# A change to a kernel

A Trainium2 kernel in raw Bass. Each change is traced through the code before it is run; then its result is given, and at the end why.

## The inputs

The reference program's inputs, by name, type and shape:

~~~text
L0_attn_x: float32 [1, 1024, 256]
L0_attn_Wq: float32 [16, 256, 16]
L0_attn_bq: float32 [16, 16]
L0_attn_Wk: float32 [16, 256, 16]
L0_attn_bk: float32 [16, 16]
L0_attn_Wv: float32 [16, 256, 16]
L0_attn_bv: float32 [16, 16]
L0_attn_Wo: float32 [256, 256]
L0_attn_bo: float32 [256]
L0_ffn_router_w: float32 [32, 256]
L0_ffn_router_b: float32 [32]
L0_ffn_gate_w: float32 [32, 192, 256]
L0_ffn_up_w: float32 [32, 192, 256]
L0_ffn_down_w: float32 [32, 256, 192]
L0_ffn_shared_gate_w: float32 [192, 256]
L0_ffn_shared_up_w: float32 [192, 256]
L0_ffn_shared_down_w: float32 [256, 192]
L1_attn_wq: float32 [256, 256]
L1_attn_wk: float32 [256, 256]
L1_attn_wv: float32 [256, 256]
L1_attn_wo: float32 [256, 256]
L1_ffn_w_norm: float32 [256]
L1_ffn_w_router: float32 [256, 32]
L1_ffn_w_gate: float32 [32, 256, 176]
L1_ffn_w_up: float32 [32, 256, 176]
L1_ffn_w_down: float32 [32, 176, 256]
L1_ffn_sw_gate: float32 [256, 704]
L1_ffn_sw_up: float32 [256, 704]
L1_ffn_sw_down: float32 [704, 256]
L1_ffn_w_shared_gate: float32 [256, 1]
~~~

## The kernel

This version passes the check below. Parts that the changes do not touch are left out, as marked.

~~~python
import numpy as np
import concourse.bass as bass
from concourse import mybir
from contextlib import ExitStack
F32 = mybir.dt.float32
BF16 = mybir.dt.bfloat16
I32 = mybir.dt.int32
U32 = mybir.dt.uint32
ALU = mybir.AluOpType
ACT = mybir.ActivationFunctionType
AX = mybir.AxisListType
P = 128
T = 1024
NT = T // P
D = 256
KD = D // P
H = 16
DH = D // H
HG = 4
NG = H // HG
CH = 512
NC = T // CH
TPC = CH // P
E = 32
K = 4
# ... lines 26 to 29 left out
SKIP = float(1 << 20)
# ... lines 31 to 36 left out
HM = H // KD
NPROD = 7
KQ = NPROD * DH
NSH = 2
KX = KQ + NSH
GP = HG * DH
INTER = (192, 176)
SHARED = (192, 704)
HALF = P // 2
FULL = 1
SFULL = tuple(w // P for w in SHARED)
UPC = 2 * FULL + 1
EW = KD * UPC * P + D
SHARED_AT = (0, NC * (SFULL[0] + 1))
TILES = (64, 32)
E0 = (0, TILES[0])
NR = (E, E + 1)
# ... lines 54 to 64 stand in the diff
def exp_steps():
    out = [(0, b) for b in range(TPC)]
    for b in range(TPC):
        out += [(1, b), (1, TPC + b)]
    return out
STEPS = exp_steps()
NSTEP = len(STEPS)
# ... lines 72 to 83 left out
RB = 3
# ... lines 85 to 88 left out
def schedule():
    rest = [("max", 0, u) for u in range(CHUNK_UNITS[0], NMAX)] + [("rows", 0, 1)]
    out = [("max", 0, u) for u in range(CHUNK_UNITS[0])] + [("rows", 0, 0)] + rest[:OWN_AHEAD]
    rest = rest[OWN_AHEAD:]
    last = NG * NSTEP
    for st in range(last + 2):
# ... lines 95 to 107 left out
        if g + 1 < NG:
            for c in range(NC):
                if s == ROWS_AT[c]:
                    more.append(("rows", g + 1, c))
# ... lines 112 to 115 left out
        for p in range(2):
            if st < last:
# ... lines 118 to 125 left out
UNITS = [x for x in SCHEDULE if x[0] in ("max", "rows", "turn")]
UNIT_NO = {x: n for n, x in enumerate(UNITS)}
EMPTIED = [sum(y[0] != "rows" for y in UNITS[:n + 1]) for n in range(len(UNITS))]
ROWS_DONE = [sum(y[0] == "rows" for y in UNITS[:n + 1]) for n in range(len(UNITS))]
# ... lines 130 to 134 left out
         ("attention1", TPC), ("output1", NT), ("experts1", NT), ("sum1", NT))
SCALED = {name: n + 1 for n, (name, _) in enumerate(NORMS)}
NORMED = {name: sum(t for _, t in NORMS[:n]) for n, (name, _) in enumerate(NORMS)}
# ... lines 138 to 143 stand in the diff
    def __init__(self, eng, sem):
        self.eng, self.sem, self.n = eng, sem, 0
    def step(self, ins):
        self.n += 1
        ins.then_inc(self.sem, 1)
    def wait(self, back=0):
        self.eng.wait_ge(self.sem, self.n - back)
    def link(self, ins):
        self.step(ins)
        self.wait()
def build(nc, a, out):
    ctx = ExitStack()
    with ctx:
        sems = {}
        def S(name):
            if name not in sems:
                sems[name] = ctx.enter_context(nc.semaphore(name))
            return sems[name]
# ... lines 162 to 174 left out
        def sb(name, shape, dt=F32):
            return ctx.enter_context(nc.sbuf_tensor(name, shape, dt))
        token_rows = [nc.dram_tensor(f"token_rows{L}", (T, W), F32).ap() for L in range(2)]
# ... lines 178 to 181 left out
        hb = sb("hb", [P, NT, D])
# ... lines 183 to 185 left out
        before = sb("before", [P, P], BF16)
# ... lines 187 to 196 left out
        w_qkv = sb("w_qkv", [P, 3, KD, D])
        w_o = sb("w_o", [P, KD, D])
        bias_qkv = sb("bias_qkv", [P, 3, KD])
# ... lines 200 to 202 left out
        V = sb("V", [P, NT, H, 32])
        w_sgu = sb("w_sgu", [P, KD, 2 * SHARED[1]])
        w_sdn = sb("w_sdn", [P, SFULL[1] + 1, D])
        w_rt = sb("w_rt", [P, KD, E + 1])
        b_rt = sb("b_rt", [P, E])
        w_nm = sb("w_nm", [P, D])
        QA = sb("QA", [P, H, T], BF16)
        KA = sb("KA", [P, H, T], BF16)
        X = sb("X", [P, 10240])
# ... lines 212 to 214 left out
        parts_first = X[:, 7168:10240].bitcast(BF16).rearrange("p (j r t) -> p j r t", j=2, r=PARTS)
        parts_k = sb("parts_k", [P, PARTS, T], BF16)
        parts_q = w_sdn[:, :, :].rearrange("p c n -> p (c n)").bitcast(BF16).rearrange("p (r t) -> p r t", r=PARTS)
# ... lines 218 to 221 left out
        probs = X[:, 0:PB * 2048].rearrange("p (n h t) -> p n h t", n=PB, h=HG)
        pv_sb = X[:, PB * 2048:PB * 2048 + 1024].rearrange("p (n t) -> p n t", n=2)
        y = hb
        swapped = X[:, 0:2 * T].rearrange("p (a t) -> p a t", a=2)
        by_cos = X[:, 2 * T:4 * T].rearrange("p (a t) -> p a t", a=2)
        rden = sb("rden", [P, 2, TPC, HG])
        mx = sb("mx", [P, 2, NT, HG])
        nb = sb("nb", [P, NT, NSH, HG], BF16)
        mT = sb("mT", [NSH * HG, T], BF16)
# ... lines 231 to 239 stand in the diff
        sums = [t.rearrange("p (t n) -> p t n", t=NT) for t in
# ... lines 241 to 250 stand in the diff
                .rearrange("p (t k a n) -> p t k a n", t=NT, k=K, a=2)
        in_tile = X[:, 9216:10240].bitcast(BF16).rearrange("p (t k n) -> p t k n", t=NT, k=K)
# ... lines 253 to 267 stand in the diff
        after_end = sb("after_end", [E, TILES[0]], BF16)
        upto = sb("upto", [E, 2, E], BF16)
        upto_n = sb("upto_n", [E, 2 * E], BF16)
# ... lines 271 to 274 left out
        tixf = sb("tixf", [P, NT, K])
        picked = sb("picked", [P, NT, E], BF16)
        gate = sb("gate", [P, NT, K])
        gall = sb("gall", [P, NT, E])
        gsum = sb("gsum", [P, NT])
        sgate = sb("sgate", [P, NT])
        cnt = sb("cnt", [E, 1])
        levels = sb("levels", [E, NT])
        ntile = sb("ntile", [E, 1])
        tbeg = sb("tbeg", [P, E])
# ... lines 285 to 295 stand in the diff
        @block.sync
        def _(sp):
            xt = a["x"].rearrange("(t p) d -> p t d", p=P)
# ... lines 299 to 309 left out
            def expert_constants(L):
# ... lines 311 to 314 left out
                sp.dma_start(w_sdn[:, 0:f, :], a[f"sdn{L}"][0:f * P, :].rearrange("(c p) n -> p c n", p=P))\
                  .then_inc(S(f"w_shared{L}"), 16)
                sp.dma_start(w_sdn[0:SHARED[L] - f * P, f, :], a[f"sdn{L}"][f * P:SHARED[L], :])\
                  .then_inc(S(f"w_shared{L}"), 16)
            def zero_outs():
                for k in range(K):
# ... lines 321 to 325 left out
            for L in range(2):
# ... lines 327 to 333 left out
                for m in range(KD):
# ... lines 335 to 347 left out
                for g in range(NG):
                    for c in range(NC if g else 0):
# ... lines 350 to 361 left out
                        if g == 2 and c == 0:
                            for x in range(2, NG):
                                sp.wait_ge(S(f"qa_rows{L}_{x}"), 16 * 2 * NPROD)
# ... lines 365 to 375 stand in the diff
                    by_token = token_rows[L].rearrange("(t p) n -> p t n", p=P)
                    if L == 0:
                        sp.wait_ge(S("normed"), NORMED["experts0"] + TPC)
# ... lines 379 to 382 left out
                    sp.wait_ge(S(f"slot_no{L}"), 1)
                    sp.dma_start(by_token[:, :, D:W], xn[:, :, D:W]).then_inc(S("rows_out"), 16)
                sp.wait_ge(S(f"attn_proj{L}"), NT)
# ... lines 386 to 400 stand in the diff
                    for k, dst in enumerate(sums):
                        sp.dma_start(dst[:, n * TPC:(n + 1) * TPC, :],
                                     outs[L][k * T + n * CH:k * T + (n + 1) * CH, :].rearrange("(t p) d -> p t d", p=P))\
# ... lines 404 to 410 left out
        def _(pool):
            ch = Chain(pool, S("pool_own"))
            ch.step(pool.memset(empty[:, :], 0.0))
            ch.step(pool.iota(own_first[:, :], pattern=[[P, ROW_RING]], base=0, channel_multiplier=1,
                              allow_small_or_imprecise_dtypes=True))
            ch.step(pool.memset(row_limit[:, :], float(T)))
            ch.step(pool.memset(spare_row[:, :], float(2 * T)))
# ... lines 418 to 424 left out
            ch.step(pool.iota(iota_t[:, :], pattern=[[1, TILES[0]]], base=0, channel_multiplier=0,
# ... lines 426 to 448 left out
            for L in range(2):
                if L == 1:
                    pool.wait_ge(S("e_down"), TILES[0])
# ... lines 452 to 454 left out
                else:
                    pool.wait_ge(*left(1, 0, 1, 2))
                    for j in range(2):
# ... lines 458 to 462 left out
                        pool.tensor_tensor(qkf(1, j), by_rows(by_cos[:, j, :]), by_rows(swapped[:, j, :]), ALU.add)\
# ... lines 464 to 466 left out
                for st in range(NG * NSTEP):
# ... lines 468 to 472 left out
                    off = b * P - c * CH
                    block_p = probs[:, st % PB, :, off:off + P]
                    pool.wait_ge(S(f"exp{L}"), 2 * st + 2)
# ... lines 476 to 487 stand in the diff
                        pool.wait_ge(S("e_tr"), E0[L] + i - ROW_RING + 1)
                        pool.wait_ge(S("e_pick"), E0[L] + i - ROW_RING + 1)
                    pool.indirect_dma_start(
                        out=rows[:, r, :], out_offset=None, in_=token_rows[L],
                        in_offset=bass.IndirectOffsetOnAxis(ap=row_of_slot[L][:, i:i + 1], axis=0),
                        bounds_check=T - 1, oob_is_err=False).then_inc(S(f"rows_{r}"), 16)
                def rows_to_outs(i):
                    pool.wait_ge(S("e_sb"), E0[L] + i + 1)
                    pool.indirect_dma_start(
                        out=outs[L], out_offset=bass.IndirectOffsetOnAxis(ap=token[L][:, i:i + 1], axis=0),
                        in_=erows[:, i % OUT_RING, :], in_offset=None,
# ... lines 499 to 511 stand in the diff
            pe.wait_ge(S("consts"), 1)
            def turn_out(tag, n):
                return S("xT_act" if n == 0 else "xT_dve"), turned(tag) + KD
            def transposes(tag, src, ready):
                for n in range(NC):
                    pe.wait_ge(*ready[n])
                    for k in range(KD):
                        for i in range(TPC):
                            mm = pe.transpose(ps[:, KD * n + k, i * P:(i + 1) * P],
                                              src[:, TPC * n + i, k * P:(k + 1) * P], identf[:, :])
                        mm.then_inc(S("turned"), 1)
            for L in range(2):
                first = NORMED["attention0a" if L == 0 else "attention1"]
                transposes(f"a{L}", xn, [(S("normed"), first + TPC),
                                         (S("normed"), first + NT) if L == 0 else (S("normed_dve"), NT)])
                pe.wait_ge(S(f"w_qkv{L}"), 16)
                def qk_unit(u):
# ... lines 529 to 533 left out
                    for k in range(KD):
                        mm = pe.matmul(ps[:, 4 + u % 4, :], w_qkv[:, j, k, m * P:(m + 1) * P],
                                       xT[:, k, n * CH:(n + 1) * CH], start=(k == 0), stop=(k == KD - 1))
                    mm.then_inc(S(f"qk_ps{L}"), 1)
                for u in range(4):
                    qk_unit(u)
                for i in range(NT):
                    pe.wait_ge(S(f"qk_sb{L}"), i // 2 + 1)
                    dst = ps[:, 4 + i // 2, i % 2 * D:(i % 2 + 1) * D]
                    for k in range(KD):
                        mm = pe.matmul(dst, xT[:, k, i * P:(i + 1) * P], w_qkv[:, 2, k, :],
                                       start=(k == 0), stop=(k == KD - 1))
                    mm.then_inc(S(f"v_ps{L}"), 1)
                for u in range(4, 8 if L == 1 else 6):
                    qk_unit(u)
                def unit(x):
                    n = UNIT_NO[x]
                    bank = n % RB
# ... lines 552 to 556 left out
                    if x[0] == "max":
                        _, g, u = x
                        _, i, h0, nh, s0, w = MAX_UNITS[u]
                        for j in range(nh):
                            h = HG * g + h0 + j
                            diag = s0 + w == (i + 1) * P
                            mm = pe.matmul(ps[:, bank, j * w:(j + 1) * w], QA[0:KQ, h, i * P:(i + 1) * P],
                                           KA[0:KQ, h, s0:s0 + w], start=True, stop=not diag)
                            if diag:
                                mm = pe.matmul(ps[:, bank, (j + 1) * w - P:(j + 1) * w], identb[:, :], mask_q[:, :],
                                               start=False, stop=True)
                    elif x[0] == "rows":
                        _, g, c = x
                        pe.wait_ge(S(f"neg_max{L}"), NC * g + c + 1)
                        for i in range(TPC):
                            mm = pe.matmul(ps[0:NSH * HG, bank, i * P:(i + 1) * P],
                                           nb[:, TPC * c + i, :, :].rearrange("p a h -> p (a h)"), identb[:, :],
                                           start=True, stop=True)
                    else:
                        pe.wait_ge(S(f"pv_sb{L}"), x[1] + 1)
                        for i in range(TPC):
                            mm = pe.transpose(ps[:, bank, i * P:(i + 1) * P], pv_sb[:, x[1] % 2, i * P:(i + 1) * P],
                                              identf[:, :])
                    mm.then_inc(S(f"unit{L}"), 1)
                def scores(st, p):
# ... lines 582 to 588 left out
                    for x in range(2):
                        h = HG * g + 2 * p + x
                        mm = pe.matmul(ps[:, 4 + 2 * p + x, off:CH], KA[0:KX, h, b * P:(b + 1) * P],
                                       QA[0:KX, h, c * CH + off:(c + 1) * CH], start=True, stop=True)
                    mm.then_inc(S(f"sc{L}"), 1)
                def weigh(st):
# ... lines 595 to 603 left out
                    for x in range(HG):
                        mm = pe.matmul(ps[32 * x:32 * x + 32, RB, off:CH], V[:, b, HG * g + x, :],
                                       probs[:, st % PB, x, off:CH], start=(b == 0), stop=(b == TPC * (c + 1) - 1))
                    mm.then_inc(S(f"pv{L}"), 1)
                def seed_output(bank):
                    pe.matmul(ps[:, bank, :], ones_row[:, :], bias_o2[:, :, :], start=True, stop=False)
                for x in SCHEDULE:
# ... lines 611 to 617 left out
                    if x == ("score", 0, 0):
                        pe.wait_ge(S(f"v_sb{L}"), NT)
                        pe.wait_ge(S("v_pad"), 1 + 2 * L)
                        pe.wait_ge(S(f"qk_sb{L}"), 2 * KD * NC)
# ... lines 622 to 638 left out
                for i in range(NT):
# ... lines 640 to 642 left out
                    for k in range(KD):
                        mm = pe.matmul(dst, xT[:, k, i * P:(i + 1) * P], w_o[:, k, :],
                                       start=(k == 0 and L == 1),
                                       stop=(k == KD - 1 and (L == 1 or i % 2 == 1)))
                    mm.then_inc(S(f"attn_proj{L}"), 1)
# ... lines 648 to 650 left out
                for i in range(NT):
                    if i % TPC == 0:
                        pe.wait_ge(*turn_out(f"f{L}", i // TPC))
                    for k in range(KD):
                        mm = pe.matmul(ps[:, 4 + i // TPC, i % TPC * NR[L]:(i % TPC + 1) * NR[L]],
                                       xT[:, k, i * P:(i + 1) * P], w_rt[:, k, 0:NR[L]],
                                       start=(k == 0), stop=(k == KD - 1))
                    if i % TPC == TPC - 1:
                        mm.then_inc(S(f"logits_ps{L}"), 1)
                pe.wait_ge(S(f"w_shared{L}"), 48)
                nsc = SFULL[L] + 1
                def shared_up(u):
# ... lines 663 to 665 left out
                    for x in range(2 if j < SFULL[L] else 1):
                        col = (x * SFULL[L] + j if j < SFULL[L] else 2 * SFULL[L]) * P
                        for k in range(KD):
                            mm = pe.matmul(ps[:, 2 * (u % 2) + x, :], w_sgu[:, k, col:col + P],
                                           xT[:, k, n * CH:(n + 1) * CH], start=(k == 0), stop=(k == KD - 1))
                    mm.then_inc(S("s_gu"), 1)
# ... lines 672 to 675 left out
                if L == 0:
                    for j in range(NT):
                        mm = pe.matmul(ps[0:E, 5, 0:1], picked[:, j, :], ones[:, 0:1], start=(j == 0), stop=(j == NT - 1))
                    mm.then_inc(S("counts"), 1)
                for i in range(NT):
                    for j in range(i + 1):
                        mm = pe.matmul(ps[:, 4, i * E:(i + 1) * E], (ones if j < i else before)[:, :],
                                       picked[:, j, :], start=(j == 0), stop=(j == i))
                mm.then_inc(S(f"ranks{L}"), 1)
                if L == 0:
# ... lines 686 to 691 left out
                    pe.matmul(ps[0:1, 5, P:P + TILES[0]], ones[0:E, 0:1], after_end[:, :], start=True, stop=True)\
                      .then_inc(S("texp_ps"), 1)
                def list_tokens():
                    wide = 2 * TILES[L]
                    parts = token_parts(L)
                    for q in range(QUARTERS):
                        pe.wait_ge(S("token_hi"), NT * L + QT * (q + 1))
                        pe.wait_ge(S("listed"), 2 * QUARTERS * L + 2 * (q + 1))
                        for i in range(QT * q, QT * (q + 1)):
                            for k in range(K):
                                mm = pe.matmul(ps[:, 5, 2 * P:2 * P + wide], at_place[:, i, k, :],
                                               parts[:, i, k, :, :].rearrange("p a n -> p (a n)"),
                                               start=(i == 0 and k == 0), stop=(i == NT - 1 and k == K - 1))
                    mm.then_inc(S("token_ps"), 1)
# ... lines 706 to 709 left out
                actv = acts[:, 0:nsc * T].rearrange("p (c t) -> p c t", c=nsc)
                pe.wait_ge(S("zero_rest"), 4 * (L + 1))
                def shared_down(i):
                    pe.wait_ge(S(f"s_act{L}"), nsc * (i // TPC + 1))
# ... lines 714 to 720 stand in the diff
                    shared_down(i)
                def e_transpose(blk, r, first):
                    i = blk * ROW_RING + r
                    pe.wait_ge(S(f"rows_{r}"), 16 * (R0[L] + blk + 1))
                    if not (first and r < 2):
                        pe.wait_ge(S("rowsT"), E0[L] + i - 1)
                    for k in range(KD):
                        mm = pe.transpose(ps[:, r % 2, k * P:(k + 1) * P], rows[:, r, k * P:(k + 1) * P], identf[:, :])
# ... lines 729 to 773 stand in the diff
        def _(act):
            for L in range(2):
                def xT_copy(tag):
                    for k in range(KD):
# ... lines 778 to 899 left out
                for i in range(TPC if L == 0 else NT):
                    norm(i, xn[:, i, 0:D] if L == 0 else hb[:, i, :], xres[:, i, :])
                xT_copy(f"f{L}")
                srest, erest = SHARED[L] - SFULL[L] * P, HALF
# ... lines 904 to 906 left out
                if L == 1:
                    nc.scalar.activation(gall[:, :, :], gall[:, :, :], ACT.Exp).then_inc(S(f"gate_exp{L}"), 1)
                    nc.scalar.activation(sgate[:, :], lg[:, :, E], ACT.Tanh, scale=0.5).then_inc(S("sgate"), 1)
                parts = token_parts(L)
                for u in range(nsc * NC):
                    if u == 2:
                        if L == 0:
                            act.wait_ge(S("in_tile"), 1)
                        for i in range(NT):
                            for k in range(K):
                                ins = nc.scalar.activation(parts[:, i, k, 0, :], (in_tile if L == 0 else onehot)[:, i, k, :],
                                                           ACT.Copy, scale=float(i * P + (k - K) * T))
# ... lines 919 to 922 left out
                    if u % nsc < SFULL[L]:
                        ins = nc.scalar.activation(ssilu[:, u % 2, :], ps[:, 2 * (u % 2), :], ACT.Silu)
                    else:
                        ins = nc.scalar.activation(ssilu[HALF:HALF + srest, u % 2, :], ps[0:srest, 2 * (u % 2), :],
                                                   ACT.Silu)
                    ins.then_inc(S("s_silu"), 1)
                if L == 0:
                    for i in range(NT):
                        act.wait_ge(S("sh_down"), i + 1)
                        nc.scalar.activation(shout[:, i, :], ps[:, 6 + i % 2, 0:D], ACT.Copy).then_inc(S("sh_sb"), 1)
# ... lines 933 to 956 stand in the diff
                e_block(TILES[L] // RING - 1, False, True)
                act.wait_ge(S("scaled"), SCALED[f"sum{L}"])
                for i in range(NT):
                    norm(i, shout[:, i, :], shout[:, i, :])
        @block.vector
        def _(dve):
            ch = Chain(dve, S("dve_own"))
            v = nc.vector
            def inv_sqrt(dst, src, eps, t0, t1):
                y, half, sq, big = (t[:, t0:t1] for t in (dst, rs_half, rs_sq, rs_big))
                ch.step(v.tensor_scalar(sq, src, eps, None, ALU.add))
                ch.link(v.tensor_scalar(half, src, eps, -0.5, ALU.add, ALU.mult))
                ch.link(v.tensor_scalar(y.bitcast(I32), sq.bitcast(I32), -0.5, float(0x5F3759DF), ALU.mult, ALU.add))
# ... lines 970 to 972 left out
                ch.link(v.scalar_tensor_tensor(sq, sq, 5.0 / 3.0, sq, ALU.add, ALU.mult))
                ch.link(v.scalar_tensor_tensor(y, sq, 1.25, big, ALU.add, ALU.mult))
                ch.link(v.tensor_tensor(sq, y, y, ALU.mult))
                ch.link(v.tensor_tensor(sq, sq, half, ALU.mult))
                ch.link(v.scalar_tensor_tensor(y, sq, 1.5, y, ALU.add, ALU.mult))
# ... lines 978 to 985 left out
            def add_normed(stage, src, last=False):
                for i in range(NT):
                    dve.wait_ge(S("normed"), NORMED[stage] + i + 1)
                    ins = v.tensor_tensor(xres[:, i, :], xres[:, i, :], src[:, i, :], ALU.add)
# ... lines 990 to 1004 left out
            def xT_copy(tag):
                for k in range(KD):
                    dve.wait_ge(S("turned"), NC * turned(tag) + KD + k + 1)
# ... lines 1008 to 1014 left out
            for L in range(2):
# ... lines 1016 to 1026 left out
                if L == 1:
                    dve.wait_ge(S("rope"), 32)
                    for j in range(2):
# ... lines 1030 to 1036 left out
                        v.tensor_tensor(q, by_rows(by_cos[:, j, :]), by_sin, ALU.add).then_inc(S("roped"), 1)
# ... lines 1038 to 1099 left out
                for n, tiles in enumerate(halves):
# ... lines 1101 to 1124 left out
                    with nc.allow_low_precision(reason="zeros and ones"):
                        v.tensor_reduce(picked[:, t0:t1, :], onehot[:, t0:t1].rearrange("p t k e -> p t e k"), AX.X,
                                        ALU.add).then_inc(S(f"picked{L}"), 1)
                srest, erest = SHARED[L] - SFULL[L] * P, HALF
                nsc = SFULL[L] + 1
                actv = acts[:, 0:nsc * T].rearrange("p (c t) -> p c t", c=nsc)
                def shared_mult(u):
# ... lines 1132 to 1136 left out
                    else:
                        up = slice(HALF, HALF + srest)
# ... lines 1139 to 1158 left out
                if L == 1:
                    dve.wait_ge(S("sgate"), 1)
# ... lines 1161 to 1185 left out
                v.tensor_copy(xn[:, :, SLOTS_AT:GATES_AT], slot[:, :, :]).then_inc(S(f"slot_no{L}"), 1)
# ... lines 1187 to 1191 left out
                def at_places(q):
                    those = slice(QT * q, QT * (q + 1))
                    v.tensor_tensor(at_place[:, those, :, :],
                                    iota_p[:, :].rearrange("p (a b n) -> p a b n", a=1, b=1).broadcast_to([P, QT, K, P]),
                                    place[:, those, :].rearrange("p t (k o) -> p t k o", o=1)
                                    .broadcast_to([P, QT, K, P]), ALU.is_equal).then_inc(S("listed"), 1)
                def tokens():
# ... lines 1199 to 1207 left out
                    v.tensor_tensor(row_of_slot[L][:, :], token_row, fill, ALU.add).then_inc(S("tokens"), 1)
                if L == 0:
                    dve.wait_ge(S("texp_ps"), 1)
                    v.tensor_scalar(texp_i[:, :], ps[0:1, 5, P:P + TILES[0]], float(E - 1), None, ALU.min)\
                     .then_inc(S("tile_expert"), 1)
                    ch.link(v.tensor_copy(slot_i, slot[:, :, :]))
                    ch.step(v.tensor_scalar(place_i, slot_i, P - 1, None, ALU.bitwise_and))
                    ch.link(v.tensor_scalar(tile_i, slot_i, 7, None, ALU.arith_shift_right))
                    ch.step(v.tensor_copy(place, place_i))
                    ch.link(v.tensor_copy(tile_no, tile_i))
                    v.tensor_tensor(in_tile, iota_t[:, :].rearrange("p (a b n) -> p a b n", a=1, b=1)
                                    .broadcast_to([P, NT, K, TILES[0]]),
                                    tile_no.rearrange("p t (k o) -> p t k o", o=1).broadcast_to([P, NT, K, TILES[0]]),
# ... lines 1221 to 1231 left out
                else:
                    ch.link(v.scalar_tensor_tensor(place, tixf[:, :, :], float(-CAP), slot[:, :, :],
                                                   ALU.mult, ALU.add))
# ... lines 1235 to 1238 left out
                        shared_mult(u)
                        if u == LIST_AFTER[1] + 1:
                            tokens()
# ... lines 1242 to 1270 stand in the diff
                    dve.wait_ge(S("e_gate"), E0[L] + i + 1)
# ... lines 1272 to 1295 stand in the diff
                        gated(range(TPC + 2 * n, TPC + 2 * n + 2))
                        if n == 1:
                            dve.wait_ge(S("sh_sb"), NT + NT)
                    for k in range(K):
                        dve.wait_ge(S(f"sum_in_{n}_{k}"), 16 * (L + 1))
                        ins = v.tensor_tensor(shout[:, t0:t1, :], shout[:, t0:t1, :], sums[k][:, t0:t1, :], ALU.add)
                        if k < K - 1:
# ... lines 1303 to 1305 left out
                    for i in tiles:
                        ch.step(v.bn_stats(stats[:, i, :], shout[:, i, :]))
                scales(0, NT)
                add_normed(f"sum{L}", shout, last=(L == 1))
def kernel(**inputs):
# ... lines 1311 to 1323 left out
    d["bqkv"] = np.stack([f(g[f"L0_attn_{n}"].reshape(D)).reshape(KD, P)
# ... lines 1325 to 1330 left out
    def up(gate, upw):
# ... lines 1332 to 1363 left out
~~~

## The check

Each version is built for the chip and then run in the instruction-level simulator with its race detector on. The run must end, and the outputs must be finite and agree with the reference within bounds. A version can fail by a data race, a semaphore race, a deadlock, NaN or inf, wrong values, a read of memory that it has not written, or a refusal by the build. The simulator fills memory that was never written with NaN and refuses most reads of bytes that still belong to an earlier tile. The race detector takes semaphore waits and drains, with what follows from them, as order. Queue order serves between TensorE's matmuls and transposes, except in the row-tile case below; on another engine it does not order a compute instruction's write after an earlier compute instruction's read, whatever the distance. It also counts as data races, when nothing orders them, two engines on one PSUM bank and 32-partition quadrant, reads included; two matmuls from different row tiles of one tiling mode into one bank and quadrant; and two Pool instructions in which different Q7 cores both read or both write the same 16 partitions, the cores being counted from each operand's start partition. A wait on an engine's compute instruction covers its earlier compute instructions. Most reads of SBUF or PSUM bytes last written under another tensor's name are refused, padding included.

## Change 1, to the kernel above

~~~diff
--- before.py
+++ after.py
@@ -54,11 +54,12 @@
 RING = 4
 ROW_RING = 8
 OUT_RING = 4
+LAG = RING - 1
+ROWS_EARLY = ROW_RING + 2 * LAG - 1
 SPARE = 16
 QUARTERS = 4
 QT = NT // QUARTERS
 R0 = (0, TILES[0] // ROW_RING)
-W0 = (0, TILES[0] // RING)
 SLOTS_AT = D
 GATES_AT = D + K
 W = D + 2 * K
@@ -138,6 +139,8 @@
 DVE_PARTS = ((0, 0), (0, 1))
 POOL_PARTS = ((1, 0), (1, 1))
 TURNS = tuple(f"{x}{L}" for L in range(2) for x in ("a", "y", "f"))
+def shared_bank(L, i):
+    return (6 if L == 0 or i < TPC else 0) + i % 2
 def turned(tag):
     return KD * TURNS.index(tag)
 class Chain:
@@ -231,9 +234,9 @@
         acts = QA[:, :, :].rearrange("p h t -> p (h t)").bitcast(F32)
         KAf = KA[:, :, :].rearrange("p h t -> p (h t)").bitcast(F32)
         erows = X[:, 0:OUT_RING * D].rearrange("p (r n) -> p r n", r=OUT_RING)
-        rowsT = X[:, 1088:1600].rearrange("p (r k n) -> p r k n", r=2, k=KD)
-        eact = X[:, 1600:2112].rearrange("p (r n) -> p r n", r=2)
-        esilu = X[:, 2112:2624].rearrange("p (r n) -> p r n", r=2)
+        rowsT = X[:, 1024:2048].rearrange("p (r k n) -> p r k n", r=RING, k=KD)
+        eact = X[:, 2048:3072].rearrange("p (r n) -> p r n", r=RING)
+        esilu = X[:, 3072:4096].rearrange("p (r n) -> p r n", r=RING)
         ssilu = X[:, 3072:4096].rearrange("p (r n) -> p r n", r=2)
         shout = X[:, 4096:6144].rearrange("p (t n) -> p t n", t=NT)
         Vall = V[:, :, :, :].rearrange("p a b c -> p (a b c)")
@@ -241,10 +244,10 @@
                 (X[:, 6144:8192], X[:, 8192:10240], Vall[:, 0:2048], Vall[:, 2048:4096])]
         onehot = X[:, 8192:9216].rearrange("p (t k e) -> p t k e", t=NT, k=K)
         prod = X[:, 9216:10240].rearrange("p (t k e) -> p t k e", t=NT, k=K)
-        w_ex = KAf[:, 0:RING * EW].rearrange("p (r n) -> p r n", r=RING)
-        w_rest = KAf[:, RING * EW:RING * (EW + D)].rearrange("p (r n) -> p r n", r=RING)
-        rows = KAf[:, RING * (EW + D):RING * (EW + D) + ROW_RING * W].rearrange("p (r n) -> p r n", r=ROW_RING)
         Vf = V[:, :, :, :].rearrange("p a b c -> p (a b c)")
+        w_ex = KAf[:, 0:ROW_RING * EW].rearrange("p (r n) -> p r n", r=ROW_RING)
+        w_rest = X[:, 6144:6144 + ROW_RING // 2 * D].rearrange("p (r n) -> p r n", r=ROW_RING // 2)
+        rows = Vf[:, 0:ROW_RING * W].rearrange("p (r n) -> p r n", r=ROW_RING)
         at_place = Vf[:, 0:2048].bitcast(BF16).rearrange("p (t k n) -> p t k n", t=NT, k=K)
         def token_parts(L):
             return Vf[:, 2048:2048 + NT * K * TILES[L]].bitcast(BF16)\
@@ -253,15 +256,15 @@
         empty = sb("empty", [P, D])
         own_first = sb("own_first", [P, ROW_RING])
         own = sb("own", [P, ROW_RING])
-        mine = sb("mine", [P, RING, K])
-        egate = sb("egate", [P, RING])
+        mine = Vf[:, ROW_RING * W:ROW_RING * (W + K)].rearrange("p (r k) -> p r k", r=ROW_RING)
+        egate = Vf[:, ROW_RING * (W + K):ROW_RING * (W + K + 1)]
         token = [sb(f"token{L}", [P, TILES[L]], I32) for L in range(2)]
         row_of_slot = [sb(f"row_of_slot{L}", [P, TILES[L]], I32) for L in range(2)]
         row_limit = sb("row_limit", [P, 1])
         spare_row = sb("spare_row", [P, TILES[0]])
-        token_less = X[:, 2624:2624 + TILES[0]]
-        filler = X[:, 2688:2688 + TILES[0]]
-        token_rows_i = X[:, 2880:2880 + TILES[0]].bitcast(I32)
+        token_less = X[:, 7168:7168 + TILES[0]]
+        filler = X[:, 7232:7232 + TILES[0]]
+        token_rows_i = X[:, 7424:7424 + TILES[0]].bitcast(I32)
         iota_e = sb("iota_e", [P, E])
         iota_t = sb("iota_t", [P, TILES[0]])
         iota_p = sb("iota_p", [P, P], BF16)
@@ -285,11 +288,11 @@
         tend = sb("tend", [E, 1])
         dest = sb("dest", [P, NT, E])
         slot = sb("slot", [P, NT, K])
-        slot_i = X[:, 2944:2944 + NT * K].bitcast(I32).rearrange("p (t k) -> p t k", t=NT)
-        place_i = X[:, 2752:2752 + NT * K].bitcast(I32).rearrange("p (t k) -> p t k", t=NT)
-        tile_i = X[:, 2784:2784 + NT * K].bitcast(I32).rearrange("p (t k) -> p t k", t=NT)
-        place = X[:, 2816:2816 + NT * K // 2].bitcast(BF16).rearrange("p (t k) -> p t k", t=NT)
-        tile_no = X[:, 2848:2848 + NT * K].rearrange("p (t k) -> p t k", t=NT)
+        slot_i = X[:, 7488:7488 + NT * K].bitcast(I32).rearrange("p (t k) -> p t k", t=NT)
+        place_i = X[:, 7296:7296 + NT * K].bitcast(I32).rearrange("p (t k) -> p t k", t=NT)
+        tile_i = X[:, 7328:7328 + NT * K].bitcast(I32).rearrange("p (t k) -> p t k", t=NT)
+        place = X[:, 7360:7360 + NT * K // 2].bitcast(BF16).rearrange("p (t k) -> p t k", t=NT)
+        tile_no = X[:, 7392:7392 + NT * K].rearrange("p (t k) -> p t k", t=NT)
         texp_i = sb("texp_i", [1, TILES[0]], I32)
         ps = ctx.enter_context(nc.psum_tensor("ps", [P, 8, CH], F32))
         block = ctx.enter_context(nc.Block())
@@ -365,11 +368,13 @@
                             expert_constants(L)
                 if L == 0:
                     zero_outs()
-                def weights_in(r, e):
+                def expert_in(r, e):
                     sp.dma_start(w_ex[:, r, :], a[f"ex{L}"][bass.ds(e, 1)].rearrange("o p n -> (o p) n"))\
-                      .then_inc(S(f"w_ex_{r}"), 16)
-                    sp.dma_start(w_rest[0:HALF, r, :], a[f"dn{L}"][bass.ds(e, 1)].rearrange("o p n -> (o p) n"))\
-                      .then_inc(S(f"w_rest_{r}"), 16)
+                      .then_inc(S(f"w_{r}"), 16)
+                def rest_in(r, e):
+                    at = HALF * (r % 2)
+                    sp.dma_start(w_rest[at:at + HALF, r // 2, :], a[f"dn{L}"][bass.ds(e, 1)].rearrange("o p n -> (o p) n"))\
+                      .then_inc(S(f"w_{r}"), 16)
                 def expert_of(i):
                     return i if L == 1 else sp.value_load(texp_i[0:1, bass.ds(i, 1)], min_val=0, max_val=E - 1)
                 def rows_out():
@@ -386,15 +391,20 @@
                 if L == 0:
                     rows_out()
                     sp.wait_ge(S("tile_expert"), 1)
-                for r in range(RING):
-                    weights_in(r, expert_of(r))
+                for r in range(ROW_RING):
+                    e = expert_of(r)
+                    expert_in(r, e)
+                    rest_in(r, e)
                 if L == 1:
                     rows_out()
-                with sp.Fori(RING, TILES[L] - RING + 1, RING) as i0:
-                    for r in range(RING):
-                        e = expert_of(i0 + r)
-                        sp.wait_ge(S("e_down"), E0[L] + i0 + (r - RING + 1))
-                        weights_in(r, e)
+                with sp.Fori(ROW_RING, TILES[L] - ROW_RING + 1, ROW_RING) as i0:
+                    for r in range(0, ROW_RING, 2):
+                        pair = expert_of(i0 + r), expert_of(i0 + (r + 1))
+                        for x, e in enumerate(pair):
+                            sp.wait_ge(S("e_down"), E0[L] + i0 + (r + x - ROW_RING + 1))
+                            expert_in(r + x, e)
+                        for x, e in enumerate(pair):
+                            rest_in(r + x, e)
                 for x in range(OUT_RING):
                     sp.wait_ge(S(f"written_{x}"), 16 * (E0[L] + TILES[L]) // OUT_RING)
                 for n in range(NC):
@@ -476,12 +486,12 @@
                     pool.affine_select(out=block_p, in_=block_p, compare_op=ALU.is_ge, fill=0.0, base=0,
                                        pattern=[[0, HG], [1, P]], channel_multiplier=-1).then_inc(S(f"masked{L}"), 1)
                 pool.wait_ge(S(f"attn_proj{L}"), NT)
-                ch.link(pool.memset(rows, 0.0))
                 f = SFULL[L]
                 pool.memset(acts[HALF:P, f * T:(f + 1) * T], 0.0).then_inc(S("zero_rest"), 1)
                 pool.memset(w_sdn[HALF:P, f, :], 0.0).then_inc(S("zero_rest"), 1)
-                pool.memset(eact[HALF:P, :, P:2 * P], 0.0).then_inc(S("zero_rest"), 1)
-                pool.memset(w_rest[HALF:P, :, :], 0.0).then_inc(S("zero_rest"), 1)
+                for x in range(2):
+                    no = HALF * (1 - x)
+                    pool.memset(eact[no:no + HALF, x::2, P:2 * P], 0.0).then_inc(S("zero_rest"), 1)
                 def rows_in(i):
                     r = i % ROW_RING
                     if i >= ROW_RING:
@@ -499,13 +509,13 @@
                         bounds_check=K * T + SPARE * TILES[0] - 1, oob_is_err=False).then_inc(S(f"written_{i % OUT_RING}"), 16)
                 pool.wait_ge(S("tokens"), L + 1)
                 pool.wait_ge(S("rows_out"), 32 * (L + 1))
-                for i in range(ROW_RING):
+                for i in range(ROWS_EARLY):
                     rows_in(i)
                 if L == 1:
                     pool.wait_ge(S("outs_zero"), 16 * K)
                 for i in range(TILES[L]):
-                    if i + ROW_RING < TILES[L]:
-                        rows_in(i + ROW_RING)
+                    if i + ROWS_EARLY < TILES[L]:
+                        rows_in(i + ROWS_EARLY)
                     rows_to_outs(i)
         @block.tensor
         def _(pe):
@@ -714,7 +724,7 @@
                     if i >= 2:
                         pe.wait_ge(S("sh_sb"), NT * L + i - 1)
                     for j in range(nsc):
-                        mm = pe.matmul(ps[:, 6 + i % 2, 0:D], actv[:, j, i * P:(i + 1) * P], w_sdn[:, j, :],
+                        mm = pe.matmul(ps[:, shared_bank(L, i), 0:D], actv[:, j, i * P:(i + 1) * P], w_sdn[:, j, :],
                                        start=(j == 0), stop=(j == nsc - 1))
                     mm.then_inc(S("sh_down"), 1)
                 for i in range(NT if L == 0 else TPC):
@@ -729,45 +739,45 @@
                     mm.then_inc(S("e_tr"), 1)
                 def e_up(blk, r, first):
                     i = blk * ROW_RING + r
-                    w = r % RING
                     pe.wait_ge(S("rowsT"), E0[L] + i + 1)
-                    pe.wait_ge(S(f"w_ex_{w}"), 16 * (W0[L] + blk * (ROW_RING // RING) + r // RING + 1))
-                    if not (first and r < 2):
-                        pe.wait_ge(S("e_act"), 2 * (E0[L] + i - 1))
+                    pe.wait_ge(S(f"w_{r}"), 32 * (R0[L] + blk + 1))
+                    if not (first and r < RING):
+                        pe.wait_ge(S("e_act"), 2 * (E0[L] + i - RING + 1))
                     for m in range(UPC):
                         for k in range(KD):
                             col = (k * UPC + m) * P
-                            mm = pe.matmul(ps[:, 2 + r % 2, m * P:(m + 1) * P], w_ex[:, w, col:col + P],
-                                           rowsT[:, r % 2, k, :], start=(k == 0), stop=(k == KD - 1))
+                            mm = pe.matmul(ps[:, 2 + r % RING, m * P:(m + 1) * P], w_ex[:, r, col:col + P],
+                                           rowsT[:, r % RING, k, :], start=(k == 0), stop=(k == KD - 1))
                     mm.then_inc(S("e_up"), 1)
                 def e_down(blk, r, first):
                     i = blk * ROW_RING + r
-                    w = r % RING
                     pe.wait_ge(S("e_act"), 2 * (E0[L] + i) + 2)
-                    pe.wait_ge(S(f"w_rest_{w}"), 16 * (W0[L] + blk * (ROW_RING // RING) + r // RING + 1))
                     if not (first and r < 2):
                         pe.wait_ge(S("e_sb"), E0[L] + i - 1)
-                    pe.matmul(ps[:, 4 + r % 2, 0:D], eact[:, r % 2, 0:P], w_ex[:, w, KD * UPC * P:EW],
+                    pe.matmul(ps[:, 6 + r % 2, 0:D], eact[:, r % RING, 0:P], w_ex[:, r, KD * UPC * P:EW],
                               start=True, stop=False)
-                    mm = pe.matmul(ps[:, 4 + r % 2, 0:D], eact[:, r % 2, P:2 * P], w_rest[:, w, :],
+                    mm = pe.matmul(ps[:, 6 + r % 2, 0:D], eact[:, r % RING, P:2 * P], w_rest[:, r // 2, :],
                                    start=False, stop=True)
                     mm.then_inc(S("e_down"), 1)
                 def e_block(blk, first, last):
                     for r in range(ROW_RING):
-                        if not (last and r == ROW_RING - 1):
-                            e_transpose(blk + (r + 1) // ROW_RING, (r + 1) % ROW_RING, first and r + 1 < ROW_RING)
+                        ahead, behind = r + LAG, r - LAG
+                        if not (last and ahead >= ROW_RING):
+                            e_transpose(blk + ahead // ROW_RING, ahead % ROW_RING, first and ahead < ROW_RING)
                         e_up(blk, r, first)
-                        if not (first and r == 0):
-                            e_down(blk + (-1 if r == 0 else 0), (r - 1) % ROW_RING, first)
+                        if not (first and behind < 0):
+                            e_down(blk + behind // ROW_RING, behind % ROW_RING, first)
                 pe.wait_ge(S("dest_done"), L + 1)
                 pe.wait_ge(S(f"s_act{L}"), nsc * NC)
                 pe.wait_ge(S("sh_sb"), NT + TPC * L)
-                e_transpose(0, 0, True)
+                for r in range(LAG):
+                    e_transpose(0, r, True)
                 e_block(0, True, False)
                 with pe.Fori(1, TILES[L] // ROW_RING - 1) as blk:
                     e_block(blk, False, False)
                 e_block(TILES[L] // ROW_RING - 1, False, True)
-                e_down(TILES[L] // ROW_RING - 1, ROW_RING - 1, False)
+                for r in range(ROW_RING - LAG, ROW_RING):
+                    e_down(TILES[L] // ROW_RING - 1, r, False)
                 for i in range(TPC if L == 1 else NT, NT):
                     shared_down(i)
         @block.scalar
@@ -933,24 +943,26 @@
                 def e_tile(blk, r, first):
                     i = blk * RING + r
                     act.wait_ge(S("e_tr"), E0[L] + i + 1)
-                    if not (first and r < 2):
-                        act.wait_ge(S("e_up"), E0[L] + i - 1)
-                    nc.scalar.activation(rowsT[:, r % 2, :, :].rearrange("p k n -> p (k n)"),
+                    if not first:
+                        act.wait_ge(S("e_up"), E0[L] + i - RING + 1)
+                    nc.scalar.activation(rowsT[:, r, :, :].rearrange("p k n -> p (k n)"),
                                          ps[:, r % 2, 0:D], ACT.Copy).then_inc(S("rowsT"), 1)
                 def e_silu(blk, r, first):
                     i = blk * RING + r
                     act.wait_ge(S("e_up"), E0[L] + i + 1)
-                    if not (first and r < 2):
-                        act.wait_ge(S("e_act"), 2 * (E0[L] + i - 1))
-                    nc.scalar.activation(esilu[:, r % 2, 0:P], ps[:, 2 + r % 2, 0:P], ACT.Silu).then_inc(S("e_silu"), 1)
-                    nc.scalar.activation(esilu[HALF:HALF + erest, r % 2, P:2 * P], ps[0:erest, 2 + r % 2, 2 * P:3 * P],
+                    if not first:
+                        act.wait_ge(S("e_act"), 2 * (E0[L] + i - RING + 1))
+                    nc.scalar.activation(esilu[:, r, 0:P], ps[:, 2 + r, 0:P], ACT.Silu).then_inc(S("e_silu"), 1)
+                    nc.scalar.activation(esilu[HALF:HALF + erest, r, P:2 * P], ps[0:erest, 2 + r, 2 * P:3 * P],
                                          ACT.Silu).then_inc(S("e_silu"), 1)
                 def e_block(blk, first, last):
                     for r in range(RING):
-                        if not (last and r == RING - 1):
-                            e_tile(blk + (r + 1) // RING, (r + 1) % RING, first and r + 1 < RING)
+                        ahead = r + LAG
+                        if not (last and ahead >= RING):
+                            e_tile(blk + ahead // RING, ahead % RING, first and ahead < RING)
                         e_silu(blk, r, first)
-                e_tile(0, 0, True)
+                for r in range(LAG):
+                    e_tile(0, r, True)
                 e_block(0, True, False)
                 with act.Fori(1, TILES[L] // RING - 1) as blk:
                     e_block(blk, False, False)
@@ -1242,29 +1254,31 @@
                     def gated(tiles):
                         for i in tiles:
                             dve.wait_ge(S("sh_down"), NT + i + 1)
-                            v.scalar_tensor_tensor(shout[:, i, :], ps[:, 6 + i % 2, 0:D], sgate[:, i:i + 1], hb[:, i, :],
+                            v.scalar_tensor_tensor(shout[:, i, :], ps[:, shared_bank(L, i), 0:D], sgate[:, i:i + 1], hb[:, i, :],
                                                    ALU.mult, ALU.add).then_inc(S("sh_sb"), 1)
                     gated(range(TPC))
                 ch.link(v.tensor_copy(own[:, :], own_first[:, :]))
                 def e_pick(blk, r):
                     dve.wait_ge(S(f"rows_{r}"), 16 * (R0[L] + blk + 1))
-                    v.scalar_tensor_tensor(mine[:, r % RING, :], rows[:, r, SLOTS_AT:GATES_AT], own[:, r:r + 1],
+                    v.scalar_tensor_tensor(mine[:, r, :], rows[:, r, SLOTS_AT:GATES_AT], own[:, r:r + 1],
                                            rows[:, r, GATES_AT:W], ALU.is_equal, ALU.mult).then_inc(S("e_pick"), 1)
                 def e_gate(blk, r):
                     i = blk * ROW_RING + r
                     dve.wait_ge(S("e_pick"), E0[L] + i + 1)
-                    v.tensor_reduce(egate[:, r % RING:r % RING + 1], mine[:, r % RING, :], AX.X, ALU.add)\
+                    v.tensor_reduce(egate[:, r:r + 1], mine[:, r, :], AX.X, ALU.add)\
                      .then_inc(S("e_gate"), 1)
                 def e_mult(blk, r, first):
                     i = blk * ROW_RING + r
                     dve.wait_ge(S("e_silu"), 2 * (E0[L] + i) + 2)
-                    if not (first and r < 2):
-                        dve.wait_ge(S("e_down"), E0[L] + i - 1)
-                    v.tensor_tensor(eact[:, r % 2, 0:P], ps[:, 2 + r % 2, P:2 * P], esilu[:, r % 2, 0:P], ALU.mult)\
+                    if not (first and r < RING):
+                        dve.wait_ge(S("e_down"), E0[L] + i - RING + 1)
+                    bank = 2 + r % RING
+                    v.tensor_tensor(eact[:, r % RING, 0:P], ps[:, bank, P:2 * P], esilu[:, r % RING, 0:P], ALU.mult)\
                      .then_inc(S("e_act"), 1)
                     up = slice(HALF, HALF + erest)
-                    v.tensor_tensor(eact[0:erest, r % 2, P:2 * P], ps[up, 2 + r % 2, 2 * P:3 * P],
-                                    esilu[up, r % 2, P:2 * P], ALU.mult).then_inc(S("e_act"), 1)
+                    at = HALF * (r % 2)
+                    v.tensor_tensor(eact[at:at + erest, r % RING, P:2 * P], ps[up, bank, 2 * P:3 * P],
+                                    esilu[up, r % RING, P:2 * P], ALU.mult).then_inc(S("e_act"), 1)
                 def e_out(blk, r, first):
                     i = blk * ROW_RING + r
                     dve.wait_ge(S("e_down"), E0[L] + i + 1)
@@ -1272,24 +1286,30 @@
                     if not (first and r < OUT_RING):
                         dve.wait_ge(S(f"written_{r % OUT_RING}"),
                                     16 * (E0[L] // OUT_RING + ROW_RING // OUT_RING * blk + r // OUT_RING))
-                    v.tensor_scalar(erows[:, r % OUT_RING, :], ps[:, 4 + r % 2, 0:D], egate[:, r % RING:r % RING + 1], None,
+                    v.tensor_scalar(erows[:, r % OUT_RING, :], ps[:, 6 + r % 2, 0:D], egate[:, r:r + 1], None,
                                     ALU.mult).then_inc(S("e_sb"), 1)
                 def e_block(blk, first, last):
                     for r in range(ROW_RING):
-                        e_pick(blk, r)
+                        ahead, behind = r + LAG, r - LAG
+                        if not (last and ahead >= ROW_RING):
+                            e_pick(blk + ahead // ROW_RING, ahead % ROW_RING)
                         e_mult(blk, r, first)
+                        if not last and ahead == ROW_RING - 1:
+                            dve.wait_ge(S("e_pick"), E0[L] + blk * ROW_RING + ROW_RING)
+                            v.tensor_scalar(own[:, :], own[:, :], float(ROW_RING * P), None, ALU.add).then_inc(S("own"), 1)
+                            dve.wait_ge(S("own"), L * (TILES[0] // ROW_RING - 1) + blk + 1)
                         e_gate(blk, r)
-                        if not (first and r == 0):
-                            e_out(blk + (-1 if r == 0 else 0), (r - 1) % ROW_RING, first)
-                    if not last:
-                        v.tensor_scalar(own[:, :], own[:, :], float(ROW_RING * P), None, ALU.add).then_inc(S("own"), 1)
-                        dve.wait_ge(S("own"), L * (TILES[0] // ROW_RING - 1) + blk + 1)
+                        if not (first and behind < 0):
+                            e_out(blk + behind // ROW_RING, behind % ROW_RING, first)
                 last = TILES[L] // ROW_RING - 1
+                for r in range(LAG):
+                    e_pick(0, r)
                 e_block(0, True, False)
                 with dve.Fori(1, last) as blk:
                     e_block(blk, False, False)
                 e_block(last, False, True)
-                e_out(last, ROW_RING - 1, False)
+                for r in range(ROW_RING - LAG, ROW_RING):
+                    e_out(last, r, False)
                 for n, tiles in enumerate(halves):
                     t0, t1 = tiles[0], tiles[-1] + 1
                     if L == 1:
~~~

### Trace

1. Hunks in order.
 - Constants: LAG = 3, ROWS_EARLY = 8 + 6 - 1 = 13, W0 gone.
 - `shared_bank`: 6/7, or 0/1 for L = 1, i >= 4.
 - X views: rowsT 1024:2048, eact 2048:3072, esilu 3072:4096, all four slots deep.
 - w_ex fills KAf. w_rest is X 6144:7168, two experts per slot. rows, mine and egate go to V.
 - Listing scratch moves to X 7168:7520.
 - SP: `w_{r}` gets two DMAs per tile, loaded in pairs.
 - Pool: the rows and w_rest memsets go, eact is zeroed by alternating halves, 13 early gathers.
 - PE: transposes 3 ahead, downs 3 behind; banks 0/1, 2-5, 6/7.
 - ACT: 3 ahead. DVE: picks 3 ahead, outputs 3 behind, the own update moves.

2. Sizes. EW = 2·3·128 + 256 = 1024, and 8·1024 = 8192 fp32, exactly KA's 16·1024 bf16. rows takes 8·264 = 2112 of V's 4096, mine 2112:2144, egate 2144:2152. w_rest takes 4·256 = 1024. Scratch: token_less 7168, filler 7232, place_i 7296, tile_i 7328, place 7360:7376, tile_no 7392, token_rows_i 7424:7488, slot_i 7488:7520. They are disjoint and lie below onehot at 8192. Printed views cause no clash; lines 212-214, 218-221 and 271-274 are left out.

3. rows sits on at_place (0:2048) and token_parts (2048 up). Can a gather land while PE still lists? `pool.wait_ge(S("tokens"), L + 1)` precedes the first gather. tokens() reads the listing result in PSUM, whose matmuls `token_ps` counts. The lines of that wait are left out, but `tokens` follows the listing's data. mine and egate are written only after `rows_{r}` or `e_pick`, so later still.

4. The rows memset is removed, while gathers use `bounds_check=T - 1, oob_is_err=False`, so empty slots keep old bytes. Are those bytes NaN or unwritten? at_place is 4096 bf16 zeros and ones, all of V 0:2048, on all partitions. The remaining 64 columns hold token_parts, finite bf16 numbers listed for PE. An fp32 made of two finite bf16 halves takes its exponent from the upper half, so it is finite. All are views of V, so the name agrees. The results of empty slots are steered by `spare_row` to extra rows of outs or past its `bounds_check`. Garbage stays finite and outside the K·T rows read back.

5. w_rest upper memset is removed. Tile r even stores at 0:64, odd at 64:128; `e_down` contracts all 128 partitions of slot r // 2. eact: Pool zeroes [64:128] of slots 0, 2 and [0:64] of slots 1, 3; DVE writes `at = HALF * (r % 2)`. So the foreign half is multiplied by zero. Is it written? e_down(0) is issued at r = 3, after e_up(1) waited `w_1` >= 32. e_down(8) comes after e_up(9) waited w_1 >= 64. The last, e_down(62), follows e_up(63).

6. Can a load overwrite a half still being read? In the loop for pair (8, 9), SP waits e_down >= 1 and >= 2 before either `rest_in`. Both readers of slot 0 are done. Trips run 8..56 for L = 0 and 8, 16, 24 for L = 1. Wait values on w_r: 32·(blk+1), then base R0[1] = 8 gives 32·9. Both DMAs are needed for each, and the next pair of increments follows the e_down that follows the wait. No partial count can satisfy it.

7. zero_rest: acts, w_sdn and two eact memsets give 4 per layer, as `4 * (L + 1)` asks. Pool cores: three start at 64, one at 0, covering different partitions. The last affine_select precedes through attn_proj.

8. PE rings.
 - Transpose i into bank i%2 waits rowsT >= i-1, so copy i-2 is done.
 - e_up i into bank 2 + i%4 waits e_act >= 2(i-3), both products of tile i-4, which themselves waited for silu.
 - e_down i into 6 + i%2 waits e_sb >= i-1, so output i-2 is done.
 - First trips: banks 2, 3 are free by s_act, 4 by dest_done, 5 by tokens (through rows_r), 6/7 by sh_sb >= 8, or 12 in L = 1.

9. Late shared_down in L = 1: i = 4 goes to bank 0, whose last reader is the rowsT copy of tile 30; e_up waited for it. i = 6 waits sh_sb >= 13, the read of tile 4. DVE reads the same `shared_bank`. No mixing with e_out on 6/7.

10. ACT and DVE rings. rowsT i waits e_up >= i-3 (tile i-4). esilu i waits e_act for i-4. eact i waits e_down >= i-3. esilu shares bytes with ssilu: PE waits `s_act` nsc·NC before any e_up, and ACT waits e_up, so DVE's reads have ended.

11. mine on DVE, a write after a read on one queue: e_pick(i+3) reuses the slot that e_gate(i-5) read. e_out(i-5), in trip i-2, needs e_gate complete, by the unchanged `dve.wait_ge(S("e_gate"), ...)`. egate i against e_out(i-8): e_mult(i) waits e_down(i-4), which waited e_sb of tile i-6.

12. own: at r = 4 picks 0..7 of the block are issued; the wait for E0 + 8·blk + 8 closes reads before the add. The `own` wait 7L + blk + 1 precedes pick (blk+1, 0) at r = 5. Seven updates in L = 0 agree with the base for L = 1.

13. Deadlock through Pool's order? rows_in(i+13) waits e_tr and e_pick >= i+6, tile i+5, before rows_to_outs(i). PE reaches transpose i+5 in trip i+2 after e_down(i-2), needing e_out(i-4), needing written i-8. DVE picks i+5 in trip i+2 after e_out(i-2), needing written i-6. Both are already issued by Pool. First trip: rows_in(12) needs tile 4 picked, in DVE's trip 1, with no output due. One more early gather would still lean on older writes only. At the end no gathers remain and the three trailing downs and outputs drain.

14. PE against ACT: trip i transposes i+3, needing copy i+1, made by ACT in its trip i-2. ACT's copy i+3 needs e_up i-1, already issued. PE's e_down(i-3) needs product i-3, whose e_mult needs e_down(i-7). No cycle.

15. Reuse at layer ends. sums go into X 6144 up and V only after all `written_x`, which follow e_out, hence the last reads of w_rest, rows and egate. For L = 1 SP loads w_rest after attn_proj, when probs and pv_sb have been read.

16. Legality. e_mult has one SBUF and one PSUM input, starts at 0 or 64. The matmul operands start at partition 0. Sixteen printed value loads on SP instead of eight in L = 0 might press on registers; the Trainium skill does not say what limit the builder has.

17. Weighing: no certain fault is found. The riskiest access is the gather into V without memset, closed by the `tokens` wait and the finite bytes of at_place; next is the shared w_rest slot, closed by the paired e_down waits. Residual risk lies in unseen X views and registers. The forecast is a pass.

Verdict before the run: it passes the check (chance of passing: 84 in 100).

### Result

The version passed the check. It also gave the right result on a Trainium2 chip.

## Why change 1 passed

A near version failed with a data race:

~~~text
RaceCondition: Single-core race (core 0)
WRITE(own) without proper synchronization with prior op READ(own) which is DVE instruction #381, but this WRITE is only synchronized with DVE instructions through #380.
Prior Instruction I-7649 : DVE TensorScalarPtr wait:S[rows_4]>=16 out=[dt.float32@V_set+2128:[[4096, 128], [1, 4]]] in=[dt.float32@V_set+1312:[[4096, 128], [1, 4]], dt.float32@own_set+4:[[8, 128], [1, 1]], dt.float32@V_set+1316:[[4096, 128], [1, 4]]] op0=AluOpType.is_equal reverse0=False op1=AluOpType.mult reverse1=False apply_transpose=False is_tensor_scalar_addr=False is_scalar_tensor_tensor=True is_tensor_tensor_scan=False negate_second_output=False  update:S[e_pick]++1
[cut]
~~~

From that version to this one:

~~~diff
--- before.py
+++ after.py
@@ -258,5 +258,5 @@
         own = sb("own", [P, ROW_RING])
         mine = Vf[:, ROW_RING * W:ROW_RING * (W + K)].rearrange("p (r k) -> p r k", r=ROW_RING)
-        egate = sb("egate", [P, RING])
+        egate = Vf[:, ROW_RING * (W + K):ROW_RING * (W + K + 1)]
         token = [sb(f"token{L}", [P, TILES[L]], I32) for L in range(2)]
         row_of_slot = [sb(f"row_of_slot{L}", [P, TILES[L]], I32) for L in range(2)]
@@ -1266,5 +1266,5 @@
                     i = blk * ROW_RING + r
                     dve.wait_ge(S("e_pick"), E0[L] + i + 1)
-                    v.tensor_reduce(egate[:, r % RING:r % RING + 1], mine[:, r, :], AX.X, ALU.add)\
+                    v.tensor_reduce(egate[:, r:r + 1], mine[:, r, :], AX.X, ALU.add)\
                      .then_inc(S("e_gate"), 1)
                 def e_mult(blk, r, first):
@@ -1287,5 +1287,5 @@
                         dve.wait_ge(S(f"written_{r % OUT_RING}"),
                                     16 * (E0[L] // OUT_RING + ROW_RING // OUT_RING * blk + r // OUT_RING))
-                    v.tensor_scalar(erows[:, r % OUT_RING, :], ps[:, 6 + r % 2, 0:D], egate[:, r % RING:r % RING + 1], None,
+                    v.tensor_scalar(erows[:, r % OUT_RING, :], ps[:, 6 + r % 2, 0:D], egate[:, r:r + 1], None,
                                     ALU.mult).then_inc(S("e_sb"), 1)
                 def e_block(blk, first, last):
@@ -1294,8 +1294,9 @@
                         if not (last and ahead >= ROW_RING):
                             e_pick(blk + ahead // ROW_RING, ahead % ROW_RING)
+                        e_mult(blk, r, first)
                         if not last and ahead == ROW_RING - 1:
+                            dve.wait_ge(S("e_pick"), E0[L] + blk * ROW_RING + ROW_RING)
                             v.tensor_scalar(own[:, :], own[:, :], float(ROW_RING * P), None, ALU.add).then_inc(S("own"), 1)
                             dve.wait_ge(S("own"), L * (TILES[0] // ROW_RING - 1) + blk + 1)
-                        e_mult(blk, r, first)
                         e_gate(blk, r)
                         if not (first and behind < 0):
~~~

The weak place is the update of `own`, now moved inside the unrolled block. At r = 4, `ahead` is 7, so `e_pick(0, 7)` has just been issued, while `e_gate` has waited only for picks 0 to 3. Picks 4 to 7 read `own` with nothing yet ordering them before the add.

The near version had the add right after that pick. The newest DVE completion known there was gate 0, through the `e_gate` wait in `e_out(0)` at r = 3. The next DVE instruction is pick 4. This matches the message: ordered through #380, while #381, with `wait:S[rows_4]>=16`, reads `own_set+4`.

This version puts `dve.wait_ge(S("e_pick"), E0[L] + blk * ROW_RING + ROW_RING)` before the add, so e_pick >= 8 in the first block covers all eight reads. The following wait on `own` orders the write before `e_pick` of the next block. Before the change, the add stood after `e_gate(blk, 7)`, whose e_pick wait gave the same cover.

The rule comes from the check as stated: DVE queue order does not order a write after an earlier read. The message applies it.

The trace in hindsight. The forecast was right. Step 12 decided it: it names picks 0 to 7, the wait for `E0 + 8·blk + 8` and the add, which is the point where the near version failed. 

Steps 2 and 3 rested partly on left-out lines (other X views, the wait in `tokens()`), as did step 4 on how `spare_row` steers empty slots. The pass settles those for the simulator, and it also settles step 16's doubt about registers, since the build accepted the sixteen value loads. The chip gave the right result too.

Step 17 ranked the gather into V as riskiest and left `own` out of its ranking, though step 12 had closed it.

To carry over. When software pipelining issues reads of a shared operand ahead of the stage that used to wait for them, recount which reads the last wait covers before the operand is updated on the same Vector queue.
